# A change to a kernel

A Trainium2 kernel in raw Bass. Each change is traced through the code before it is run; then its result is given, and at the end why.

## The inputs

The reference program's inputs, by name, type and shape:

~~~text
x: float32 [2, 1024, 256]
ctx_768: float32 [2, 77, 192]
L0_attn_W_in: float32 [2064, 256]
L0_attn_b_in: float32 [2064]
L0_attn_in_ln_w: float32 [256]
L0_attn_in_ln_b: float32 [256]
L0_attn_W_out: float32 [256, 512]
L0_attn_out_ln_w: float32 [256]
L0_attn_out_ln_b: float32 [256]
L0_attn_smear_factor: float32 [16]
L0_attn_log_scale: float32 [16]
L0_xattn_Wq: float32 [256, 1024]
L0_xattn_Wk: float32 [192, 1024]
L0_xattn_Wv: float32 [192, 1024]
L0_xattn_Wout: float32 [1024, 256]
L0_xattn_bout: float32 [256]
L0_ffn_gate_w: bfloat16 [32, 256]
L0_ffn_bias: float32 [32]
L0_ffn_W1: bfloat16 [32, 256, 128]
L0_ffn_W3: bfloat16 [32, 256, 128]
L0_ffn_W2: bfloat16 [32, 128, 256]
L0_ffn_sw1: bfloat16 [128, 256]
L0_ffn_sw3: bfloat16 [128, 256]
L0_ffn_sw2: bfloat16 [256, 128]
L1_attn_Wq: float32 [256, 1024]
L1_attn_Wk: float32 [256, 256]
L1_attn_Wv: float32 [256, 256]
L1_attn_Wo: float32 [1024, 256]
L1_xattn_Wq: float32 [256, 256]
L1_xattn_bq: float32 [256]
L1_xattn_Wkv: float32 [512, 192]
L1_xattn_bkv: float32 [512]
L1_xattn_Wo: float32 [256, 256]
L1_xattn_bo: float32 [256]
L1_ffn_Ws1: float32 [256, 128]
L1_ffn_Ws2: float32 [128, 256]
L1_ffn_W1: float32 [8, 256, 128]
L1_ffn_W2: float32 [8, 128, 256]
L1_ffn_Wr: float32 [256, 8]
L2_attn_Wq: float32 [256, 256]
L2_attn_Wk: float32 [256, 256]
L2_attn_Wv: float32 [256, 256]
L2_attn_Wo: float32 [256, 256]
L2_xattn_Wq: float32 [256, 256]
L2_xattn_Wk: float32 [256, 192]
L2_xattn_Wv: float32 [256, 192]
L2_xattn_Wo: float32 [256, 256]
L2_xattn_bo: float32 [256]
L2_ffn_prototypes: float32 [32, 256]
L2_ffn_B: float32 [32, 16, 256]
L2_ffn_A: float32 [32, 256, 16]
L2_ffn_bias: float32 [32, 256]
L2_ffn_temp: float32 []
L3_attn_W_dq: float32 [128, 256]
L3_attn_W_uq: float32 [256, 128]
L3_attn_W_dkv: float32 [128, 256]
L3_attn_W_uk: float32 [256, 128]
L3_attn_W_uv: float32 [256, 128]
L3_attn_W_o: float32 [256, 256]
L3_xattn_g_x: float32 [256]
L3_xattn_b_x: float32 [256]
L3_xattn_g_c: float32 [192]
L3_xattn_b_c: float32 [192]
L3_xattn_Wq: float32 [256, 1024]
L3_xattn_Wk: float32 [192, 1024]
L3_xattn_Wv: float32 [192, 1024]
L3_xattn_Wo: float32 [1024, 256]
L3_ffn_ln_scale: float32 [256]
L3_ffn_ln_bias: float32 [256]
L3_ffn_attn_w: float32 [256, 256]
L3_ffn_attn_b: float32 [256]
L3_ffn_gate_w: float32 [8, 256]
L3_ffn_w1: float32 [8, 256, 1024]
L3_ffn_b1: float32 [8, 1024]
L3_ffn_w2: float32 [8, 1024, 256]
L3_ffn_b2: float32 [8, 256]
L3_ffn_next_w: float32 [256, 256]
L3_ffn_next_b: float32 [256]
~~~

## The kernel

This version passes the check below. Parts that the changes do not touch are left out, as marked.

~~~python
from contextlib import ExitStack, contextmanager
import concourse.bass as bass
from concourse import mybir
F32 = mybir.dt.float32
U32 = mybir.dt.uint32
BF16 = mybir.dt.bfloat16
ALU = mybir.AluOpType
ACT = mybir.ActivationFunctionType
AX = mybir.AxisListType
P = 128
D = 256
DC = D // P
# ... lines 13 to 45 left out
    def wait(self, at=None):
# ... lines 47 to 228 left out
def causal_units(dh):
    per = min(TB, 512 // dh)
# ... lines 231 to 241 left out
def cross_units(dh, keys, n_blocks):
# ... lines 243 to 255 left out
def attention(k, name, units, heads, dk, dh, qt, kt, v_all, o_all, kv_of=1, n_keys=N, key_rows=P):
# ... lines 257 to 260 left out
    U = len(units)
# ... lines 262 to 265 left out
    before = [sum(len(u.turns) for u in units[:i]) for i in range(U + 1)]
    G = before[-1]
    OG = units[-1].group + 1
    per = units[0].per
    with Phase(k, name) as ph:
# ... lines 271 to 273 left out
        vs = ph.sb("v", [key_rows, HB, nblk, dh]) if small else None
# ... lines 275 to 282 left out
        S = [k.ps[:, 0:2, :].rearrange("p b c -> p (b c)"), k.ps[:, 2:4, :].rearrange("p b c -> p (b c)")]
        TP = [k.ps[:, 4, :], k.ps[:, 5, :]]
        O = [k.ps[:, 6, :], k.ps[:, 7, :]]
        steps = [(p, u) for p in range(HB) for u in range(U)]
        W = HB * U
        def groups_before(n):
            return (n // U) * G + before[n % U]
        with nc.Block() as block:
            @block.sync
            def _(sp):
                with times(sp, turns) as t:
                    base = t * W
                    for p in range(HB):
                        sp.wait_ge(ph.s["values"], base + (p + 1) * U)
# ... lines 297 to 305 left out
            def _(pool):
                if not small:
                    return
                with times(pool, turns) as t:
                    for p in range(HB):
                        kh = t * HB + p if kv_of == 1 else (t * HB) // kv_of
                        pool.wait_ge(ph.s["values"], t * W + (p + 1) * U)
                        pool.sem_inc(ph.s["passed"], 1)
                        pool.tensor_copy(vs[:, p, :, :], v_all[0:key_rows, :, ds(kh * dh, dh)]).then_inc(v_ready[p], 1)
            @block.tensor
            def _(pe):
                pe.sem_inc(ph.s["values"], W)
                with times(pe, turns) as t:
                    base = t * W
                    def scores(n):
# ... lines 321 to 326 left out
                        s = S[n % 2]
# ... lines 328 to 346 left out
                    def values(n):
# ... lines 348 to 355 left out
                        for j, blocks in enumerate(u.values):
                            o = O[og % 2][:, (u.slot + j) * dh:(u.slot + j + 1) * dh]
# ... lines 358 to 370 left out
            def _(act):
                act.sem_inc(ph.s["exps"], 2)
                with times(act, turns) as t:
                    base = t * W
                    for n, (p, i) in enumerate(steps):
# ... lines 376 to 381 left out
                        for j, c0, c1 in u.exps:
                            ins = act.activation(probs[:, n % 2, c0:c1], S[n % 2][:, c0:c1], ACT.Exp,
# ... lines 384 to 386 left out
            def _(dve):
                dve.sem_inc(ph.s["moved"], 2)
                dve.sem_inc(ph.s["normed"], 2)
                with times(dve, turns) as t:
                    base = t * W
                    def maximum(n):
# ... lines 393 to 395 left out
                        if cross:
                            w = u.maxima[0][1]
                            src = S[n % 2][:, 0:GT * u.step].rearrange("p (j c) -> p j c", j=GT)[:, :, 0:w]
                            ins = dve.tensor_reduce(nmax[:, n % 2, 0:GT], src, AX.X, ALU.max, negate=True)
                        else:
                            ins = dve.tensor_reduce(nmax[:, n % 2, 0:1], S[n % 2][:, 0:u.maxima[0][1]], AX.X, ALU.max, negate=True)
# ... lines 402 to 412 left out
                    def norm(n):
# ... lines 414 to 423 left out
                        src = O[og % 2][:, 0:per * dh].rearrange("p (t d) -> p t d", d=dh)
                        h = t * HB + p
                        dst = o_all[:, tile0:tile0 + per, ds(h * dh, dh)]
                        dve.tensor_tensor(dst, src, rsum[:, og % 2, :, None].to_broadcast([P, per, dh]), ALU.mult).then_inc(ph.s["normed"], 1)
# ... lines 428 to 436 left out
class Stack:
    def __init__(self, dh, q_parts, k_parts, rows, max_rows, m0, m_row, m_chunk, q_fill=1.0):
        self.dh, self.q_parts, self.k_parts, self.rows, self.max_rows = dh, q_parts, k_parts, rows, max_rows
# ... lines 440 to 444 left out
QC = 512
# ... lines 446 to 457 left out
class Plan:
    def __init__(self, steps, key_rows, n_keys, lead, invert_at, spread_at):
# ... lines 460 to 462 left out
        self.first_unit = [sum(len(st.units) for st in steps[:s]) for s in range(len(steps) + 1)]
# ... lines 464 to 467 left out
    def lay(self, PR, C, ones):
        S = len(self.steps)
# ... lines 470 to 473 left out
        before = [add(it) for s in range(self.lead) for it in self.maxima(s)]
        for s, st in enumerate(self.steps):
            todo = self.maxima(s + self.lead) if s + self.lead < S else []
# ... lines 477 to 482 left out
            for n in range(self.first_unit[s], self.first_unit[s + 1]):
# ... lines 484 to 495 left out
        rest = [add(("spread", s, 0)) for s in range(S - self.spread_at, S)]
# ... lines 497 to 517 left out
class FirstSlot:
    def __init__(self, k, name, keep, plan, G, stack, q, kk, kv_of=1, q_pos=None, k_pos=None, side=None):
        self.plan, self.G, self.stack, self.q, self.kk, self.kv_of, self.q_pos, self.k_pos = plan, G, stack, q, kk, kv_of, q_pos, k_pos
# ... lines 521 to 523 left out
        self.ks = keep.enter_context(k.nc.sbuf_tensor(f"{name}_ks0", [P, self.KH, C, plan.n_keys], F16, **where))
# ... lines 525 to 529 left out
        pool.wait_ge(self.s["filled"], 1)
        pool.memset(self.qs[stack.m0:stack.m_row + 2, stack.m_chunk, :, :, :], stack.q_fill).then_inc(self.s["filled"], 1)
        pool.wait_ge(self.s["filled"], 2)
    def queries(self, sp):
        dh, G = self.stack.dh, self.G
        sp.wait_ge(self.s["filled"], 2)
        sp.sem_inc(self.s["loading"], 1)
        for c, r0, part in self.stack.q_parts:
            rows = self.q[part][0:G * dh].rearrange("(h d) n -> d h n", d=dh)
            for g in range(self.GB):
                sp.dma_start(self.qs[r0:r0 + dh, c, g, :, :], rows[:, :, g * QC:(g + 1) * QC]).then_inc(self.s["loaded"], 16)
    def keys(self, sp):
        dh = self.stack.dh
        sp.sem_inc(self.s["loading"], 1)
        for c, r0, part in self.stack.k_parts:
            rows = self.kk[part][0:self.KH * dh].rearrange("(h d) n -> d h n", d=dh)
            sp.dma_start(self.ks[r0:r0 + dh, :, c, :], rows[:, :, 0:self.plan.n_keys]).then_inc(self.s["loaded"], 16)
    def places(self, sp):
        sp.sem_inc(self.s["loading"], 1)
        for g in range(self.GB):
            rows = self.q_pos[0:self.G, :, g * QC:(g + 1) * QC]
            sp.dma_start(self.qs[99:102, 0, g, :, :], rows.rearrange("h r n -> r h n")).then_inc(self.s["loaded"], 16)
        sp.dma_start(self.ks[96:99, :, 0, :], self.k_pos[0:self.G, :, 0:T].rearrange("h r n -> r h n")).then_inc(self.s["loaded"], 16)
def packed_attention(k, name, plan, G, stack, q, kk, v_all, o_t, kv_of=1, q_pos=None, k_pos=None, gate=None, split=False, scratch=None, first=None):
    nc = k.nc
    dh = stack.dh
    MR = P // G
    own_sums = dh < MR
    C = len(stack.rows)
    R = stack.m_row
    GQ = QC // P
    KR = plan.key_rows
    KH = G if kv_of == 1 else 1
    steps, units = plan.steps, plan.units
    S, U = len(steps), len(units)
    PR = G // 2
    GB = T // QC
    LEAD, INV, SPR = plan.lead, plan.invert_at, plan.spread_at
    pairs = not own_sums and G == 2
    SR = P // 4
    SLOTS = 5 if split else 4 if pairs else 3
    LAG = 2 if split else 0
    FULL = 3
    def by_dve(n):
        return False
    def lows(n):
        return sum(not by_dve(m) for m in range(n + 1)), sum(by_dve(m) for m in range(n + 1))
    LOADS = LEAD // 2 + 2
    OWN = 1 if first else 0
    KEEP = SPR + 1
    RAW = SPR + 2
    TBS = S // 2
    YC = G * QC // P
    n_ld = len(stack.q_parts) * GB + len(stack.k_parts) + (GB + 1 if q_pos is not None else 0)
    items, before, beside, rest = plan.lay(PR, C, not own_sums)
    turned_at = {s: a + 1 for a, (what, s, i) in enumerate(items) if what == "turn"}
    spread_of = {s: a + 1 for a, (what, s, i) in enumerate(items) if what == "spread"}
    def parts_of(s):
# ... lines 588 to 595 stand in the diff
        adds.append(adds[-1] + PR + (units[n][1].off != units[n - 1][1].off))
    with Phase(k, name) as ph:
        qs = [first.qs if first and i == 0 else ph.sb(f"qs{i}", [P, C, GB, G, QC], F16) for i in range(LOADS)]
        ks = [first.ks if first and i == 0 else ph.sb(f"ks{i}", [P, KH, C, plan.n_keys], F16) for i in range(LOADS)]
        if first:
            ph.sems.extend(first.sems)
        in_scratch = FULL * G * QC
        probs = scratch[:, 0:in_scratch].rearrange("p (f g q) -> p f g q", g=G, q=QC) if split else ph.sb("probs", [P, SLOTS, G, QC])
        ph_hi, ph_lo = (ph.sb(n, [P, SLOTS, G, QC], F16) if split else None for n in ("p_hi", "p_lo"))
        v_hi, v_lo = (ph.sb(n, [P] + list(v_all.shape[1:]), F16) if split else None for n in ("v_hi", "v_lo"))
        nmax = ph.sb("nmax", [P, LEAD, 2, G, GQ])
        masked = wide_mask = None
        if in_reduce:
            masked, wide_mask = ph.sb("masked", [P, 3 if own_sums else 2, QC], BF16), ph.sb("wide_mask", [P, QC], BF16)
        mh, ml = ph.sb("mh", [G * GQ, LEAD, P], F16), ph.sb("ml", [G * GQ, LEAD, P], F16)
        o_raw = ph.sb("o_raw", [P, RAW, QC])
        both = ph.sb("both", [P, G, QC]) if paired else None
        sums = None if own_sums else scratch[:, in_scratch:in_scratch + 2 * QC].rearrange("p (i q) -> p i q", q=QC) if split else ph.sb("sums", [P, 2, QC])
        ones = None if own_sums else ph.sb("ones", [P, SR], F16 if split else F32)
        y_col, r_col = ph.sb("y_col", [P, 2, KEEP, YC]), ph.sb("r_col", [P, KEEP, YC])
        r_parts = ph.sb("r_parts", [P, 2, KEEP, YC], F16)
        r_row = ph.sb("r_row", [P, KEEP, QC], F16)
        spread = ph.sb("spread", [P, P], F16)
        ph.sems_of("cleared zeroed k_filled q_filled a_done maxed merged split b_done exps values evac recips inverted loading gated c_ld joined v_upper v_lower low_pool low_dve mask_ready added totaled")
        ld = [ph.sem(f"ld{i}") for i in range(LOADS)]
        m_ld = [ph.sem(f"m_ld{i}") for i in range(LEAD)]
        y_ld = [ph.sem(f"y_ld{i}") for i in range(KEEP)]
        r_ld = [ph.sem(f"r_ld{i}") for i in range(KEEP)]
        SA = [k.ps[:, i, :] for i in ((0, 1, 7) if own_sums else (0, 1))]
        NSA = len(SA)
        SB = [k.ps[0:KR, 2 + 2 * i:4 + 2 * i, :] for i in range(2)]
        X = [k.ps[:, 6, :], k.ps[:, 6, :]]
        Y = k.ps[:, 7, :]
        NX = 1
        s_ = ph.s
        EV = 1 if own_sums else 2
        n_clear = 1 if own_sums else 2
        with nc.Block() as block:
            @block.sync
            def _(sp):
                def load(tb):
                    st = steps[2 * tb]
                    slot = tb % LOADS
                    if tb >= LOADS:
                        sp.wait_ge(s_["b_done"], PR * plan.first_unit[2 * (tb - LOADS) + 2])
                    else:
                        sp.wait_ge(s_["k_filled"], slot + 1 - OWN)
                        sp.wait_ge(s_["q_filled"], slot + 1 - OWN)
                    h0, b = st.heads[0], st.batch
                    sp.sem_inc(s_["loading"], 1)
                    hk = h0 // kv_of
                    for c, r0, part in stack.q_parts:
                        rows = q[part][h0 * dh:(h0 + G) * dh].rearrange("(h d) n -> d h n", d=dh)
                        for g in range(GB):
                            sp.dma_start(qs[slot][r0:r0 + dh, c, g, :, :], rows[:, :, b * T + g * QC:b * T + (g + 1) * QC]).then_inc(ld[slot], 16)
                    for c, r0, part in stack.k_parts:
                        rows = kk[part][hk * dh:(hk + KH) * dh].rearrange("(h d) n -> d h n", d=dh)
                        sp.dma_start(ks[slot][r0:r0 + dh, :, c, :], rows[:, :, b * plan.n_keys:(b + 1) * plan.n_keys]).then_inc(ld[slot], 16)
                    if q_pos is not None:
                        for g in range(GB):
                            rows = q_pos[h0:h0 + G, :, b * T + g * QC:b * T + (g + 1) * QC]
                            sp.dma_start(qs[slot][99:102, 0, g, :, :], rows.rearrange("h r n -> r h n")).then_inc(ld[slot], 16)
                        sp.dma_start(ks[slot][96:99, :, 0, :], k_pos[h0:h0 + G, :, b * T:(b + 1) * T].rearrange("h r n -> r h n")).then_inc(ld[slot], 16)
                def maximum_rows(s):
                    st = steps[s]
                    sp.wait_ge(s_["maxed"], turned_at[s])
                    for i, m in enumerate((mh, ml)):
                        sp.dma_start(qs[(s // 2) % LOADS][R + i:R + i + 1, stack.m_chunk, st.q0 // QC, :, :], m[:, s % LEAD, :]).then_inc(m_ld[s % LEAD], 16)
                sp.dma_start(spread[:], k.a["c_spread"][0 if G == 4 else 1]).then_inc(s_["c_ld"], 16)
                for tb in range(OWN, min(LOADS, TBS)):
# ... lines 666 to 687 stand in the diff
            def _(pool):
                for i in range(OWN, LOADS):
                    pool.memset(ks[i][stack.m0:R + 2, :, stack.m_chunk, :], 1.0).then_inc(s_["k_filled"], 1)
                    pool.wait_ge(s_["k_filled"], i + 1 - OWN)
                    pool.memset(qs[i][stack.m0:R + 2, stack.m_chunk, :, :, :], stack.q_fill).then_inc(s_["q_filled"], 1)
                    pool.wait_ge(s_["q_filled"], i + 1 - OWN)
                pool.memset(r_row[:], 0.0).then_inc(s_["cleared"], 1)
                if not own_sums:
                    pool.wait_ge(s_["cleared"], 1)
                    pool.memset(ones[:], 1.0).then_inc(s_["cleared"], 1)
                pool.wait_ge(s_["cleared"], n_clear)
                if split:
                    pool.wait_ge(s_["v_upper"], 1)
                    pool.tensor_tensor(v_lo[:], v_all[:], v_hi[:], ALU.subtract).then_inc(s_["v_lower"], 1)
                    for n, (s, u) in enumerate(units):
                        w = QC - u.off
                        if not by_dve(n):
                            pool.wait_ge(s_["exps"], n + 1)
                            pool.tensor_tensor(ph_lo[:, n % SLOTS, :, 0:w], probs[:, n % FULL, :, 0:w], ph_hi[:, n % SLOTS, :, 0:w], ALU.subtract).then_inc(s_["low_pool"], 1)
                    return
                def gated(s):
                    st = steps[s]
                    pool.wait_ge(s_["evac"], EV * s + 1)
                    b0 = st.batch * T + st.q0
                    raw = o_raw[:, s % RAW, :]
                    pool.tensor_tensor(raw, raw, gate[:, st.turn, b0:b0 + QC], ALU.mult).then_inc(s_["gated"], 1)
                if paired:
                    for n in range(1, U, 2):
                        s, u = units[n]
                        d = u.off - units[n - 1][1].off
                        a_, b_ = probs[:, (n - 1) % SLOTS, :, :], probs[:, n % SLOTS, :, :]
                        w = QC - u.off
                        if n >= 2:
                            pool.wait_ge(s_["totaled"], n // 2)
                        pool.wait_ge(s_["exps"], PR * n)
                        if d:
                            pool.tensor_copy(both[:, :, 0:d], a_[:, :, 0:d]).then_inc(s_["added"], 1)
                        for pr in range(PR):
                            heads = slice(2 * pr, 2 * pr + 2)
                            pool.wait_ge(s_["exps"], PR * n + pr + 1)
                            pool.tensor_tensor(both[:, heads, d:d + w], a_[:, heads, d:d + w], b_[:, heads, 0:w], ALU.add).then_inc(s_["added"], 1)
                        if s and n == plan.first_unit[s] + 1:
# ... lines 730 to 736 stand in the diff
                        if own_sums:
                            pool.dma_start(y_col[:, 0, s % KEEP, :], o_raw[dh:P:MR, s % RAW, :]).then_inc(y_ld[s % KEEP], 16)
                        for half in range(0 if own_sums else parts_of(s)):
                            pool.dma_start(y_col[:, half, s % KEEP, :], sums[half * G * SR:(half + 1) * G * SR:SR, s % 2, :]).then_inc(y_ld[s % KEEP], 16)
                        if gate is not None:
                            b0 = st.batch * T + st.q0
                            raw = o_raw[:, s % RAW, :]
                            pool.tensor_tensor(raw, raw, gate[:, st.turn, b0:b0 + QC], ALU.mult).then_inc(s_["gated"], 1)
                    s = n - INV + 1
                    if s >= 0:
                        pool.wait_ge(s_["recips"], s + 1)
                        for x in range(2):
                            pool.dma_start(r_row[x * G:(x + 1) * G, s % KEEP, :], r_parts[:, x, s % KEEP, :]).then_inc(r_ld[s % KEEP], 16)
            @block.tensor
            def _(pe):
                def item(a):
                    what, s, i = items[a]
                    st = steps[s]
                    slot = (s // 2) % LOADS
                    sa = SA[a % NSA]
                    if what == "max":
                        if i == 0 and s % 2 == 0:
                            if first and s == 0:
                                pe.wait_ge(first.s["loaded"], 16 * n_ld)
                            else:
                                pe.wait_ge(ld[slot], 16 * n_ld * (s // 2 // LOADS + (0 if first and slot == 0 else 1)))
                        if a >= NSA:
                            pe.wait_ge(s_["maxed"], a - NSA + 1)
                        f = st.firsts[i]
                        for j in range(f.n):
                            col = j * f.step
                            q0 = (f.tile + j) * P
                            ins = pe.matmul(sa[:, col:col + f.w], qs[slot][0:stack.max_rows, 0, st.q0 // QC, f.p, q0:q0 + P],
                                            ks[slot][0:stack.max_rows, f.p if KH > 1 else 0, 0, f.key:f.key + f.w], start=True, stop=in_reduce or not f.masked)
                        if f.masked and not in_reduce:
                            ins = pe.matmul(sa[:, f.w - P:f.w], k.ident_b[:], k.mask[:], start=False, stop=True)
                    elif what == "turn":
                        pe.wait_ge(s_["maxed"], a)
                        if st.merge:
                            pe.wait_ge(s_["merged"], plan.merges[s + 1])
                        ins = pe.transpose(sa[0:G * GQ, 0:P], nmax[:, s % LEAD, 0, :, :].rearrange("p g t -> p (g t)"), k.ident[:])
                    else:
                        pe.wait_ge(s_["maxed"], a - NSA + 1)
                        pe.wait_ge(r_ld[s % KEEP], 32 * (s // KEEP + 1))
                        if s == 0:
                            pe.wait_ge(s_["cleared"], n_clear)
                            pe.wait_ge(s_["c_ld"], 16)
                        ins = pe.matmul(sa, spread[:], r_row[:, s % KEEP, :], start=True, stop=True)
                    ins.then_inc(s_["a_done"], 1)
                def scores(n, pr):
                    s, u = units[n]
                    st = steps[s]
                    slot = (s // 2) % LOADS
                    if u.first and pr == 0:
                        pe.wait_ge(m_ld[s % LEAD], 32 * (s // LEAD + 1))
                    w = QC - u.off
                    x = n * PR + pr
                    if x >= 2:
                        pe.wait_ge(s_["exps"], x - 1)
                    for half in range(2):
                        p = 2 * pr + half
                        for d, r in enumerate(stack.rows):
                            ins = pe.matmul(SB[x % 2][:, half, 0:w], ks[slot][0:r, p if KH > 1 else 0, d, u.key:u.key + KR],
# ... lines 800 to 803 left out
                def values(n):
                    s, u = units[n]
                    w = QC - u.off
                    if split:
# ... lines 808 to 816 left out
                        for t, (v, p_part) in enumerate(terms):
                            for p, h in enumerate(steps[s].heads):
                                ins = pe.matmul(X[0][p * MR:(p + 1) * MR, u.off:QC], v[:, u.vb, (h // kv_of) * MR:(h // kv_of + 1) * MR], p_part[:, n % SLOTS, p, 0:w],
# ... lines 820 to 822 left out
                    if u.first and s >= NX:
                        pe.wait_ge(s_["evac"], EV * (s - 1) + 1 if paired else EV * (s - NX + 1))
                    for p, h in enumerate(steps[s].heads):
                        v = v_all[:, u.vb, (h // kv_of) * MR:(h // kv_of + 1) * MR]
                        ins = pe.matmul(X[s % 2][p * MR:(p + 1) * MR, u.off:QC], v, probs[:, n % SLOTS, p, 0:w], start=u.first, stop=u.last)
                    if own_sums or paired:
                        ins.then_inc(s_["values"], 1)
                def pair_totals(n):
                    s, u = units[n - 1]
                    pe.wait_ge(s_["added"], adds[n // 2 + 1])
                    if n == 1:
                        pe.wait_ge(s_["cleared"], n_clear)
# ... lines 835 to 839 left out
                def totals(n):
                    s, u = units[n]
                    if n == 0:
                        pe.wait_ge(s_["cleared"], n_clear)
# ... lines 844 to 852 left out
                    n0 = plan.first_unit[s]
                    halves = parts_of(s)
                    if (n - n0) % halves < halves - 1:
                        return
                    for m in range(n - halves + 1, n + 1):
                        u, w = units[m][1], QC - units[m][1].off
                        half = (m - n0) % halves
                        for p in range(G):
                            r0 = (half * G + p) * SR
                            ins = pe.matmul(Y[r0:r0 + SR, u.off:QC], ones[:], probs[:, m % SLOTS, p, 0:w], start=m - n0 < halves, stop=u.last or m + halves >= plan.first_unit[s + 1])
                        ins.then_inc(s_["values"], 1)
                for a in before:
                    item(a)
                for pr in range(PR):
                    scores(0, pr)
                for n in range(U):
                    for pr in range(PR):
                        if n + 1 < U:
                            scores(n + 1, pr)
                        for a in beside[n][pr]:
                            item(a)
                    done = range(n, n + 1)
                    if split:
                        done = range(n - LAG - 1, n - LAG + 1) if n % 2 and n > LAG else ()
                    for m in done:
                        values(m)
                    for a in beside[n][PR]:
                        item(a)
                    for m in done if not own_sums and not paired else ():
                        totals(m)
                    if paired and n % 2 == 0 and n:
                        pair_totals(n - 1)
                    for a in beside[n][PR + 1]:
                        item(a)
                for n in range(U - LAG, U):
                    values(n)
                    totals(n)
                if paired:
                    pair_totals(U - 1)
                for a in rest:
                    item(a)
            @block.scalar
            def _(act):
                def evacuate(s):
                    act.wait_ge(s_["values"], plan.first_unit[s + 1])
                    if s >= RAW:
                        act.wait_ge(s_["maxed"], spread_of[s - RAW])
                    act.activation(o_raw[:, s % RAW, :], X[s % 2], ACT.Copy).then_inc(s_["evac"], 1)
                    if not paired:
                        evacuate_sums(s)
                def evacuate_sums(s):
                    if not own_sums:
                        if paired:
                            act.wait_ge(s_["totaled"], plan.first_unit[s + 1] // 2)
                        if s >= 2:
                            act.wait_ge(y_ld[(s - 2) % KEEP], y_full[s - 2])
                        act.activation(sums[:, s % 2, :], Y, ACT.Copy).then_inc(s_["evac"], 1)
                if KR < P:
                    act.wait_ge(s_["zeroed"], 1)
                if split:
                    act.activation(v_hi[:], v_all[:], ACT.Copy).then_inc(s_["v_upper"], 1)
# ... lines 914 to 920 stand in the diff
                        if n >= FULL:
                            lows_pool, lows_dve = lows(n - FULL)
                            if by_dve(n - FULL):
                                act.wait_ge(s_["low_dve"], lows_dve)
                            else:
                                act.wait_ge(s_["low_pool"], lows_pool)
                        act.wait_ge(s_["b_done"], n + 1)
                        act.activation(ph_hi[:, n % SLOTS, :, 0:w], SB[n % 2][:, :, 0:w], ACT.Exp)
                        act.activation(probs[:, n % FULL, :, 0:w], SB[n % 2][:, :, 0:w], ACT.Exp).then_inc(s_["exps"], 1)
                        continue
                    if n >= SLOTS:
                        act.wait_ge(s_["values"], n - SLOTS + 1)
                        if paired:
                            act.wait_ge(s_["added"], adds[(n - SLOTS) // 2 + 1])
                    for pr in range(PR):
                        x = n * PR + pr
                        act.wait_ge(s_["b_done"], x + 1)
                        act.activation(probs[0:KR, n % SLOTS, 2 * pr:2 * pr + 2, 0:w], SB[x % 2][:, :, 0:w], ACT.Exp).then_inc(s_["exps"], 1)
                    if u.first and s:
                        evacuate(s - 1)
                    if paired and s and n == plan.first_unit[s] + 1:
                        evacuate_sums(s - 1)
                evacuate(S - 1)
                if paired:
                    evacuate_sums(S - 1)
            @block.vector
            def _(dve):
                def item(a):
                    what, s, i = items[a]
                    st = steps[s]
                    sa = SA[a % NSA]
                    dve.wait_ge(s_["a_done"], a + 1)
                    if what == "max":
                        f = st.firsts[i]
                        src = sa[:, 0:f.w] if f.n == 1 else sa[:, 0:f.n * f.step].rearrange("p (t m) -> p t m", m=f.step)[:, :, 0:f.w]
                        high = nmax[:, s % LEAD, f.chunk, f.p, f.tile:f.tile + f.n]
                        if f.masked and in_reduce:
                            dve.tensor_tensor_reduce(out=masked[:, a % NSA, 0:f.w], in0=src, in1=wide_mask[:, QC - f.w:QC], scale=-1.0, scalar=3e38,
                                                     op0=ALU.add, op1=ALU.min, accum_out=high).then_inc(s_["maxed"], 1)
                        else:
                            dve.tensor_reduce(high, src, AX.X, ALU.max, negate=True).then_inc(s_["maxed"], 1)
                        if st.merge and i == len(st.firsts) - 1:
                            dve.wait_ge(s_["maxed"], a + 1)
                            both = [nmax[:, s % LEAD, c, :, :] for c in range(2)]
                            dve.tensor_tensor(both[0], both[0], both[1], ALU.min).then_inc(s_["merged"], 1)
                    elif what == "turn":
                        if s >= LEAD:
                            dve.wait_ge(m_ld[s % LEAD], 32 * (s // LEAD))
                        dve.tensor_copy(mh[:, s % LEAD, :], sa[0:G * GQ, 0:P]).then_inc(s_["split"], 1)
                        dve.wait_ge(s_["split"], s + 1)
                        dve.tensor_tensor(ml[:, s % LEAD, :], sa[0:G * GQ, 0:P], mh[:, s % LEAD, :], ALU.subtract).then_inc(s_["maxed"], 1)
                    else:
                        b0 = st.batch * T + st.q0
                        dve.wait_ge(s_["gated"] if gate is not None else s_["evac"], s + 1 if gate is not None else EV * s + 1)
                        dve.tensor_tensor(o_t[:, st.turn, b0:b0 + QC], sa, o_raw[:, s % RAW, :], ALU.mult).then_inc(s_["maxed"], 1)
                def invert(s):
                    dve.wait_ge(y_ld[s % KEEP], y_full[s])
                    y = y_col[:, 0, s % KEEP, :]
                    if parts_of(s) == 2:
                        dve.tensor_tensor(y, y, y_col[:, 1, s % KEEP, :], ALU.add).then_inc(s_["joined"], 1)
                        dve.wait_ge(s_["joined"], join[s + 1])
                    r, hi, lo = r_col[:, s % KEEP, :], r_parts[:, 0, s % KEEP, :], r_parts[:, 1, s % KEEP, :]
                    dve.reciprocal(r, y).then_inc(s_["inverted"], 1)
                    dve.wait_ge(s_["inverted"], 2 * s + 1)
                    dve.tensor_scalar(hi, r, RAISE, None, ALU.mult).then_inc(s_["inverted"], 1)
                    dve.wait_ge(s_["inverted"], 2 * s + 2)
                    dve.scalar_tensor_tensor(out=lo, in0=r, scalar=RAISE, in1=hi, op0=ALU.mult, op1=ALU.subtract).then_inc(s_["recips"], 1)
                if KR < P:
                    dve.memset(probs[HALF:P], 0.0).then_inc(s_["zeroed"], 1)
                if in_reduce:
                    dve.memset(wide_mask[:, 0:QC - P], 0.0).then_inc(s_["mask_ready"], 1)
                    dve.tensor_copy(wide_mask[:, QC - P:QC], k.mask[:]).then_inc(s_["mask_ready"], 1)
                    dve.wait_ge(s_["mask_ready"], 2)
                for a in before:
                    item(a)
                for n in range(U):
                    for part in beside[n]:
                        for a in part:
                            item(a)
                    if split and by_dve(n):
                        w = QC - units[n][1].off
                        dve.wait_ge(s_["exps"], n + 1)
# ... lines 1003 to 1010 stand in the diff
    nc = k.nc
    with Phase(k, name) as ph:
        tail_bias = ph.sb("bias", [P, D]) if bias is not None else None
        own = [ph.sb("ln_w", [P, D]), ph.sb("ln_b", [P, D])] if pre else None
        tail = Tail(ph, x_in, tail_bias, own)
        w = ph.sb("w", [P, FC, D])
        ph.sems_of("w_ld")
        n_ld = 16 * (1 + (bias is not None) + 2 * bool(pre))
        Y = [k.ps[:, b:b + 2, :].rearrange("p b (t d) -> p (b t) d", d=D) for b in (2, 6)]
        tail.y_of = lambda g: Y[g % 2]
        with nc.Block() as block:
            @block.sync
            def _(sp):
                sp.dma_start(w[:], weight_rows(wo)).then_inc(ph.s["w_ld"], 16)
                tail.load(sp, 0)
                if bias is not None:
                    sp.dma_start(tail_bias[:], bias).then_inc(ph.s["w_ld"], 16)
                if pre:
                    sp.dma_start(own[0][:], pre[0]).then_inc(ph.s["w_ld"], 16)
                    sp.dma_start(own[1][:], pre[1]).then_inc(ph.s["w_ld"], 16)
                for g in range(1, NG):
                    tail.load(sp, g)
            @block.tensor
            def _(pe):
                pe.wait_ge(ph.s["w_ld"], n_ld)
                for g in range(NG):
                    after(pe, ph.s["r_done"], max(g - 1, 0))
                    for t in range(GT):
                        tile = (g * GT + t) * P
                        for c in range(FC):
                            ins = pe.matmul(Y[g % 2][:, t, :], o_t[:, c, tile:tile + P], w[:, c, :], start=c == 0, stop=c == FC - 1)
                    ins.then_inc(ph.s["y_ready"], 1)
                    if g:
                        tail.tensor(pe, g - 1)
                tail.tensor(pe, NG - 1)
            @block.scalar
            def _(act):
                for g in range(NG):
                    tail.scalar(act, g)
            @block.vector
            def _(dve):
                dve.wait_ge(ph.s["w_ld"], n_ld)
                for g in range(NG):
                    tail.vector(dve, g)
def turn_out(k, name, o_t, dh, MR, x_in):
    nc = k.nc
    FC = o_t.shape[1]
    with Phase(k, name) as ph:
        tail = Tail(ph, x_in)
        y = k.ps[:, 0:4, :].rearrange("p t (h r) -> p t h r", r=MR)[:, :, :, 0:dh]
        tail.y_of = lambda g: y
        tail.tp = k.ps[:, 4:6, :]
        tail.by_head = dh
        with nc.Block() as block:
            @block.sync
            def _(sp):
                for g in range(NG):
                    tail.load(sp, g)
# ... lines 1069 to 1235 left out
def l0_self_attention(k, x_in, x_out):
    nc, a = k.nc, k.a
    H, E = 16, 512
    DH = E // H
# ... lines 1240 to 1243 left out
    with ExitStack() as keep:
        v_all = keep.enter_context(nc.sbuf_tensor("l0_v_all", [P, NT, E], F32))
        gate = k.res[:, 0:EC * N].rearrange("p (c n) -> p c n", n=N)
        plan = causal_plan(H, 4)
        early = FirstSlot(k, "l0a", keep, plan, 4, STACK_32, qt, kt, q_pos=q_pos, k_pos=k_pos)
# ... lines 1249 to 1425 left out
        with nc.sbuf_tensor("l0_o_t", [P, EC, N], F32) as o_t:
            packed_attention(k, "l0a", plan, 4, STACK_32, qt, kt, v_all, o_t, q_pos=q_pos, k_pos=k_pos, gate=gate, first=early)
# ... lines 1428 to 1623 left out
def l0_cross_to_l1_self_attention(k, x_in, x_out):
    nc, a = k.nc, k.a
    H, KV, DH = 16, 4, 64
# ... lines 1627 to 1629 left out
    with ExitStack() as keep:
        v_all = keep.enter_context(nc.sbuf_tensor("l1_v_all", [P, NT, FK], F32, side="right"))
        plan = causal_plan(H, 2, 3)
        early = FirstSlot(k, "l1a", keep, plan, 2, STACK_64, qt, kt, kv_of=H // KV, side="right")
# ... lines 1634 to 1660 left out
        with nc.sbuf_tensor("l1_o_t", [P, FQ // P, N], F32) as o_t:
            packed_attention(k, "l1a", plan, 2, STACK_64, qt, kt, v_all, o_t, kv_of=H // KV, split=True, first=early, scratch=k.xtr.rearrange("p c n -> p (c n)"))
# ... lines 1663 to 1678 left out
def l3_self_attention(k, x_in, x_out):
    nc, a = k.nc, k.a
    H, DH = 16, 16
    qt, kt = halves_of(k, "l3_q", D), halves_of(k, "l3_k", D)
    with ExitStack() as keep:
        MR = 2 * DH
        v_all = keep.enter_context(nc.sbuf_tensor("l3_v_all", [P, NT, H * MR], F32))
        o_t = keep.enter_context(nc.sbuf_tensor("l3_o_t", [P, H * MR // P, N], F32))
        by_head = v_all[:].rearrange("p t (h r) -> p t h r", r=MR)
        k_eff = keep.enter_context(nc.sbuf_tensor("l3_k_eff", [P, 1, D], F32))
        v_eff = keep.enter_context(nc.sbuf_tensor("l3_v_eff", [P, 1, D], F32))
        with Phase(k, "l3e") as ph:
# ... lines 1691 to 1695 left out
            with nc.Block() as block:
# ... lines 1697 to 1702 left out
                def _(pool):
                    pool.memset(by_head[:, :, :, DH:MR], 1.0).then_inc(ph.s["padded"], 1)
# ... lines 1705 to 1722 left out
        plan = causal_plan(H, 4)
        early = FirstSlot(k, "l3a", keep, plan, 4, STACK_16, qt, kt)
# ... lines 1725 to 1736 left out
        packed_attention(k, "l3a", plan, 4, STACK_16, qt, kt, v_all, o_t, first=early)
        turn_out(k, "l3o", o_t, DH, MR, None)
def context(k, name, kt, v_all, F, wk, wv, bk=None, bv=None, norm=None, pad=None):
# ... lines 1740 to 1744 left out
    with Phase(k, name) as ph:
# ... lines 1746 to 1763 left out
        split = isinstance(kt, dict)
        his, los = (ph.sb("his", [P, FC, NM], F16), ph.sb("los", [P, FC, NM], F16)) if split else (None, None)
        ph.sems_of("hi_done lo_done ld chain sd_ready turned cols prods k_moved v_moved k_st padded cleared v_cleared")
        bank = [k.ps[:, 0, :], k.ps[:, 1, :]]
        n_v = B * (F // W)
        with nc.Block() as block:
# ... lines 1770 to 1781 left out
            def _(pool):
                for t in (cb, wkb, wvb):
                    pool.memset(t[CR:P, :], 0.0).then_inc(ph.s["cleared"], 1)
                pool.wait_ge(ph.s["cleared"], 3)
                pool.memset(v_all[CR:P], 0.0).then_inc(ph.s["v_cleared"], 1)
            @block.tensor
            def _(pe):
                pe.wait_ge(ph.s["cleared"], 3)
# ... lines 1790 to 1869 left out
def cross_attention(k, name, H, DH, wq, wk, wv, wo, scale, bq=None, bk=None, bv=None, bo=None,
# ... lines 1871 to 1880 left out
    with ExitStack() as keep:
        G = 4 if DH <= 32 else 2
# ... lines 1883 to 1888 left out
        if stack:
            plan = context_plan(H, G)
            early = FirstSlot(k, f"{name}a", keep, plan, G, stack, qt, kt)
# ... lines 1892 to 1911 left out
        if stack:
            packed_attention(k, f"{name}a", plan, G, stack, qt, kt, v_all, o_t, first=early)
# ... lines 1914 to 1917 left out
def cross_operators(k, name, H, DH, shared, m_all, vp, wqt, wk, wv, wo, scale, norm=None, columns=None):
# ... lines 1919 to 1924 left out
    with Phase(k, name) as ph:
# ... lines 1926 to 1941 left out
        ph.sems_of("k_ld v_ld q_ld o_ld cleared chain sd_ready turned cols prods by_act by_dve vp_st")
# ... lines 1943 to 1949 left out
        with nc.Block() as block:
# ... lines 1951 to 1966 left out
            def _(pool):
                for t in (cb[CR:P, :], wks[CR:P, 1, :], wvs[CR:P, 1, :]):
                    pool.memset(t, 0.0).then_inc(ph.s["cleared"], 1)
            @block.tensor
            def _(pe):
                pe.wait_ge(ph.s["cleared"], 3)
# ... lines 1973 to 2096 left out
        k, s_, b = self.k, self.s, g % 2
# ... lines 2098 to 2112 left out
        k, s_, b, ch = self.k, self.s, g % 2, self.chain
# ... lines 2114 to 2152 left out
        self.before, self.before_b, self.ones = ph.sb("before", [P, P]), ph.sb("before_b", [P, P], BF16), ph.sb("ones", [P, P], BF16)
# ... lines 2154 to 2262 left out
def cross_rows(k, name, H, shared, m_all, vp, xq, bo=None, keep=None):
# ... lines 2264 to 2272 left out
    with Phase(k, name) as ph:
# ... lines 2274 to 2287 left out
        ph.sems_of("zeroed cleared scored maxed exps recips normed turned moved_d moved_a y_ready r_done counted chain ve_ready sd_ready rs_ready xn_ready xn_turned xts_ready "
                   "b_ld v_ld xin_ready")
        S = k.ps[:, 0:3, :].rearrange("p b c -> p (b c)")
# ... lines 2291 to 2293 left out
        s_ = ph.s
        with nc.Block() as block:
            @block.sync
            def _(sp):
# ... lines 2298 to 2302 left out
                if router:
# ... lines 2304 to 2306 left out
                    for c in range(rows.shape[0]):
                        sp.dma_start(rows[c], zeros[:]).then_inc(s_["cleared"], 16)
# ... lines 2309 to 2311 left out
            def _(pool):
# ... lines 2313 to 2317 left out
                for t in range(NT):
# ... lines 2319 to 2325 left out
                    if router and t == 2 * GT:
                        pool.wait_ge(s_["cleared"], 16 * (SLOTS0 // (2 * P)))
# ... lines 2328 to 2338 left out
            def _(pe):
                def scores(t):
# ... lines 2341 to 2343 left out
                    for d in range(DC):
                        for c, w in pieces:
                            ins = pe.matmul(S[:, c:c + w], xs[:, d, t * P:(t + 1) * P], m_all[:, d, i, c:c + w], start=d == 0, stop=d == DC - 1)
# ... lines 2347 to 2410 left out
            def _(act):
                def exps(t):
# ... lines 2413 to 2416 left out
                    for h in range(H):
                        ins = act.activation(probs[:, t % 2, h * KS:(h + 1) * KS], S[:, h * KS:(h + 1) * KS], ACT.Exp, bias=nmax[:, t % 2, h:h + 1],
# ... lines 2419 to 2447 left out
            def _(dve):
                ch = Count(dve, s_["chain"], 0, 0)
                def maxima(t):
                    dve.wait_ge(s_["scored"], t + 1)
                    dve.tensor_reduce(nmax[:, t % 2, :], S[:, 0:CW].rearrange("p (h m) -> p h m", m=KS), AX.X, ALU.max, negate=True).then_inc(s_["maxed"], 1)
# ... lines 2453 to 2467 left out
                def invert(t):
                    dve.wait_ge(s_["exps"], t + 1)
                    if t >= 2:
                        dve.wait_ge(s_["normed"], t - 1)
                    dve.reciprocal(rinv[:, t % 2, :], sums[:, t % 2, :]).then_inc(s_["recips"], 1)
# ... lines 2473 to 2494 left out
                invert(0)
                for n in range(1, NT + 1):
# ... lines 2497 to 2500 left out
                    if n < NT:
                        invert(n)
# ... lines 2503 to 2522 left out
def l0_cross_attention(k, route):
    a = k.a
    H, DH = 8, 128
# ... lines 2526 to 2622 left out
def experts(k, name, E, acc, gates, xt_all, w1, w2, w3=None, half=False):
    nc = k.nc
    I = P
# ... lines 2626 to 2628 left out
    with Phase(k, name) as ph:
# ... lines 2630 to 2635 left out
        ph.sems_of("x_hi x_lo h_done sl_ready hid_ready loading hid_hi hid_lo y_done added cleared")
# ... lines 2637 to 2642 left out
        LEAD = 2
# ... lines 2644 to 2647 left out
        with nc.Block() as block:
# ... lines 2649 to 2659 left out
            def _(pool):
                pool.memset(acc[:], 0.0).then_inc(ph.s["cleared"], 1)
# ... lines 2662 to 2669 left out
            def _(pe):
# ... lines 2671 to 2694 left out
                for i in range(LEAD):
                    hidden(0, i)
                for e, n in turns(pe):
                    for i in range(NG * n):
                        if n == 2 or i + LEAD < NG:
                            hidden(e, i + LEAD)
# ... lines 2701 to 2720 left out
            def _(dve):
# ... lines 2722 to 2728 left out
                dve.wait_ge(ph.s["cleared"], 1)
# ... lines 2730 to 2740 left out
                for i in range(LEAD):
                    hidden(0, i)
                for e, n in turns(dve):
# ... lines 2744 to 2752 left out
                    for i in range(NG * n):
                        if n == 2 or i + LEAD < NG:
                            hidden(e, i + LEAD)
                        add(i)
def routed_experts(k, name, route):
    nc = k.nc
    E, K, I = E0, K0, P
# ... lines 2760 to 2762 left out
    with Phase(k, name) as ph:
# ... lines 2764 to 2777 left out
        H = [k.ps[:, 2 + i, :].rearrange("p (m n) -> p m n", n=CAP0) for i in range(2)]
# ... lines 2779 to 2781 left out
        s_ = ph.s
# ... lines 2783 to 2990 left out
        s_ = ph.s
# ... lines 2992 to 3485 left out
~~~

## The check

Each version is built for the chip and then run in the instruction-level simulator with its race detector on. The run must end, and the outputs must be finite and agree with the reference within bounds. A version can fail by a data race, a semaphore race, a deadlock, NaN or inf, wrong values, a read of memory that it has not written, or a refusal by the build. The simulator fills memory that was never written with NaN and refuses most reads of bytes that still belong to an earlier tile. The race detector takes semaphore waits and drains, with what follows from them, as order. Queue order serves between TensorE's matmuls and transposes, except in the row-tile case below; on another engine it does not order a compute instruction's write after an earlier compute instruction's read, whatever the distance. It also counts as data races, when nothing orders them, two engines on one PSUM bank and 32-partition quadrant, reads included; two matmuls from different row tiles of one tiling mode into one bank and quadrant; and two Pool instructions in which different Q7 cores both read or both write the same 16 partitions, the cores being counted from each operand's start partition. A wait on an engine's compute instruction covers its earlier compute instructions. Most reads of SBUF or PSUM bytes last written under another tensor's name are refused, padding included.

## Change 1, to the kernel above

~~~diff
--- before.py
+++ after.py
@@ -588,8 +588,11 @@
         return 2 if split or pairs and len(steps[s].units) % 2 == 0 and all(u.off == 0 for u in steps[s].units[0:2]) else 1
     y_full = [16 * sum(parts_of(j) for j in range(s % KEEP, s + 1, KEEP)) for s in range(S)]
     join = [sum(parts_of(j) == 2 for j in range(s)) for s in range(S + 1)]
-    invert_after = [[s for s in range(S) if s + INV < S and plan.first_unit[s + INV + 1] - 1 == n] for n in range(U)]
+    turn_over = LAG + 1
+    at_unit = [plan.first_unit[s + 2] + 1 if split and s + 2 < S else plan.first_unit[s + INV + 1] - 1 if s + INV < S and not split else U for s in range(S)]
+    invert_after = [[s for s in range(S) if at_unit[s] == n] for n in range(U)]
     paired = not own_sums and G == 4
+    by_sp = split or paired or KR == P
     in_reduce = plan.key_rows == P
     adds = [0]
     for n in range(1, U, 2):
@@ -666,22 +669,24 @@
                     load(tb)
                 def sum_columns(s):
                     sp.wait_ge(s_["evac"], EV * (s + 1))
-                    for half in range(parts_of(s)):
+                    if own_sums:
+                        sp.dma_start(y_col[:, 0, s % KEEP, :], o_raw[dh:P:MR, s % RAW, :]).then_inc(y_ld[s % KEEP], 16)
+                    for half in range(0 if own_sums else parts_of(s)):
                         sp.dma_start(y_col[:, half, s % KEEP, :], sums[half * G * SR:(half + 1) * G * SR:SR, s % 2, :]).then_inc(y_ld[s % KEEP], 16)
                 def inverse_row(s):
                     sp.wait_ge(s_["recips"], s + 1)
                     for x in range(2):
                         sp.dma_start(r_row[x * G:(x + 1) * G, s % KEEP, :], r_parts[:, x, s % KEEP, :]).then_inc(r_ld[s % KEEP], 16)
                 for s in range(S):
-                    if (split or paired) and s > LEAD:
+                    if by_sp and s > LEAD:
                         sum_columns(s - LEAD - 1)
                     maximum_rows(s)
-                    if (split or paired) and s > LEAD:
+                    if by_sp and s > LEAD:
                         inverse_row(s - LEAD - 1)
                     tb = (s - LEAD - 1) // 2 + LOADS
                     if s >= LEAD and s % 2 and tb < TBS:
                         load(tb)
-                for s in range(S - LEAD - 1, S) if split or paired else ():
+                for s in range(S - LEAD - 1, S) if by_sp else ():
                     sum_columns(s)
                     inverse_row(s)
             @block.gpsimd
@@ -730,7 +735,7 @@
                             gated(s - 1)
                     gated(S - 1)
                     return
-                for n in range(S + INV - 1):
+                for n in range(0 if by_sp else S + INV - 1):
                     if n < S:
                         s, st = n, steps[n]
                         pool.wait_ge(s_["evac"], EV * (s + 1))
@@ -914,7 +919,7 @@
                 for n, (s, u) in enumerate(units):
                     w = QC - u.off
                     if split:
-                        if n - plan.first_unit[s] == LAG and s:
+                        if n - plan.first_unit[s] == turn_over and s:
                             evacuate(s - 1)
                         if n >= SLOTS:
                             act.wait_ge(s_["values"], n - SLOTS + 1)
@@ -1003,8 +1008,9 @@
                         dve.tensor_tensor(ph_lo[:, n % SLOTS, :, 0:w], probs[:, n % FULL, :, 0:w], ph_hi[:, n % SLOTS, :, 0:w], ALU.subtract).then_inc(s_["low_dve"], 1)
                     for s in invert_after[n]:
                         invert(s)
-                for s in range(max(S - INV, 0), S):
-                    invert(s)
+                for s in range(S):
+                    if at_unit[s] == U:
+                        invert(s)
                 for a in rest:
                     item(a)
 def project_columns(k, name, o_t, FC, wo, x_in, bias=None, pre=None):
~~~

### Trace

1. The hunks, in order.
 - Setup: `turn_over = LAG + 1`; a new `at_unit` list fixes where DVE inverts; `by_sp = split or paired or KR == P`.
 - SP: `sum_columns` gains an `own_sums` branch (`o_raw` into `y_col`, `y_ld`). The guards around `sum_columns` and `inverse_row` (`r_parts` into `r_row`, `r_ld`) widen to `by_sp`.
 - Pool: the loop that issued these DMAs runs zero trips when `by_sp` holds.
 - ACT, split only: `evacuate(s - 1)` moves from unit offset 2 to offset 3 (banks 6 and 7, `evac`).
 - DVE: the tail inverts every s with `at_unit[s] == U`.

2. Which calls change path. l0a has G = 4, dh = 32, MR = 32, so `own_sums` is false and `paired` is true: SP already carried its DMAs. l1a is split: likewise. l3a has G = 4, dh = 16, MR = 32, so `own_sums` is true and `paired` false. It uses `causal_plan(H, 4)`, and the `3 if own_sums else 2` in `masked`, allocated only under `in_reduce` (`plan.key_rows == P`), fits a causal own-sums call with KR = P. So l3a moves from Pool to SP. A context plan with KR < P and own sums stays on Pool.

3. Split evacuation: can offset 3 be missed or hang? A causal step over 512 queries needs at least 4 key blocks of 128, so offset 3 exists, on the plan's evident shape. Let f = `first_unit[s]`, a multiple of 4, with LAG = 2 and PR = 1. At odd n, PE runs `values(n-3)` and `values(n-2)`, so unit f-1 is finished at PE n = f+1. ACT at n = f+3 waits for `values` to reach f, which is met there. PE at n = f+3 issues scores(f+4), needing `exps` >= f+3, which ACT gave at unit f+2 before evacuating. Then values(f) may wait for `evac`, which ACT issues ahead of exps(f+3). No cycle appears.

4. Split inversion. invert(s) now sits at `first_unit[s + 2] + 1`. Its `y_ld` comes from sum_columns(s), after the evacuation in step s+1 at unit 3, which precedes step s+2. With a lead of 2, SP issues sum_columns(s) on trip s+3, after maximum_rows(s+2) (turned in step s) and inverse_row(s-1) (inverted in step s+1). Spread of s lies `spread_at` steps later; a spread within unit 0 or 1 of step s+2 would block DVE ahead of its own invert. The lines of `lay` that place spreads are left out, so this remains possible but unsupported. In the tail, s = S-2 and S-1 carry U and each is inverted once, before `rest`.

5. l3a, loop order on SP: can maximum_rows now hang behind inverse_row? For non-split calls `at_unit` equals the old formula, and its U entries are the old tail range. l0a, with the same plan arguments, already used this SP order. l3a evacuates at the first unit of the next step, one unit sooner than the paired sums do. maximum_rows(s) precedes inverse_row(s-LEAD-1), so PE has score rows through step s while that inverse is awaited. No hang is indicated.

6. l3a, `y_col` and `o_raw`. sum_columns(0) waits `evac` >= 1 with EV = 1, then copies o_raw[16:128:32], 4 partitions of 512, into 128 by 16: 2048 elements each side. A plain fp32 copy is legal on the SP queue. Reuse of `y_col[s % KEEP]` follows inverse_row(s-KEEP), where SP waited `recips`, after DVE read the column. ACT's rewrite of `o_raw` waits for `maxed` at `spread_of[s - RAW]`, after `r_ld`, `recips` and `y_ld`. Both are closed.

7. l3a, `r_row`: who writes it, and in what order? Pool writes all of it: `pool.memset(r_row[:], 0.0).then_inc(s_["cleared"], 1)`. Then `pool.wait_ge(s_["cleared"], n_clear)`, n_clear = 1, stood in front of the Pool DMA into `r_row[x * G:(x + 1) * G, ...]`. That wait is still on Pool, but the DMA has left for SP. `inverse_row` on SP has only `sp.wait_ge(s_["recips"], s + 1)`. Does anything behind `recips` carry `cleared`?

8. Tracing backwards for s = 0: `recips` 1 comes from DVE invert(0), which waits `y_ld`; that comes from SP, which waited `evac` 1; ACT waited `values` at `first_unit[1]`; PE increments `values` in `values(n)`. PE waits on `cleared` in three printed places: `pair_totals` at n == 1 (paired only), `totals` at n == 0 (neither paired nor own sums, or split), and the spread item with s == 0. The first two do not run in l3a: `done if not own_sums and not paired` empties the totals loop. This is the link that covered l0a and l1a.

9. The third place, spread of 0, comes after `pe.wait_ge(r_ld[...], 32)`, hence after the DMA in question, and cannot order it. Do the loads help? SP waits `k_filled` and `q_filled` up to LOADS - OWN; those Pool memsets precede the `r_row` memset, and a wait covers earlier instructions, not later ones. The `first` semaphores are earlier still. ACT's `zeroed` wait needs KR < P and is a DVE increment. DVE's `mask_ready` is its own. The few omitted lines in `scores` and `values` sit around matmul arguments and the exps wait; no printed line there names `cleared`.

10. So in l3a the SP DMA into `r_row` rows 0 to 7 and Pool's memset of the same bytes are two writes with no semaphore path between them. The Trainium skill says the engines are independent processors that synchronize only through semaphores, and that unsynchronized access to one memory is a hazard. In time the memset very probably finishes long before, so values would come out right, but the race detector counts semaphore order, not distance.

11. Weighing: the split changes show no cycle on the printed lines, and a spread-placement hang is only conjecture. The unordered Pool memset against the SP write of `r_row` holds on every schedule, provided l3a's key rows are P. A data-race report in l3a is the forecast.

Verdict before the run: it fails with a data race (chance of passing: 8 in 100).

### Result

The version failed with a data race.

~~~text
RaceCondition: Single-core race (core 0)
WRITE(l3a_r_row) without proper synchronization with prior op WRITE(l3a_r_row) which is Pool instruction #672, but this WRITE is only synchronized with Pool instructions through #671. The current op is SDMA packets on HWDGE queue of SP (qSPDynamicHW) engines 0,1,2,3 (#1121 on engine 0).
Prior Instruction I-24943 :  PL Memset wait:S[l3a_q_filled]>=2 out=[dt.float16@l3a_r_row_set:[[1536, 128], [1, 1536]]] mode=Const constant=0  update:S[l3a_cleared]++1
Current Instruction I-24750 :  SP DMACopy wait:S[l3a_recips]>=1 out=[dt.float16@l3a_r_row_set:[[1536, 4], [16, 32], [1, 16]]] in=[dt.float16@l3a_r_parts_set:[[96, 128], [1, 1], [1, 16]]] queue=qSPDynamicHW mode=Copy oob_is_err=True cce_op=AluOpType.bypass single_packet=False ant_dge_precooked=False  update:S[l3a_r_ld0]+=16
~~~

## Trying a fix

Steps 7 to 10 found it. Pool #672 is the `r_row` memset that raises `l3a_cleared`; SP's DMA of `r_parts` into `r_row`, waiting only `l3a_recips` >= 1, reaches Pool through #671. SP needs `cleared` before its first `inverse_row`, the only writer moved off Pool.

~~~diff
--- before.py
+++ after.py
@@ -675,4 +675,6 @@
                         sp.dma_start(y_col[:, half, s % KEEP, :], sums[half * G * SR:(half + 1) * G * SR:SR, s % 2, :]).then_inc(y_ld[s % KEEP], 16)
                 def inverse_row(s):
+                    if s == 0:
+                        sp.wait_ge(s_["cleared"], n_clear)
                     sp.wait_ge(s_["recips"], s + 1)
                     for x in range(2):
~~~

SP's wait for `n_clear` puts both halves of the first `r_row` DMA, and all later ones on SP, after Pool's memset. Pool reaches that memset without waiting for SP, and nothing lowers `cleared`, so no cycle arises; with `n_clear` 2 the wait is satisfied too. Reuse of `y_col` and `o_raw` looks closed. The remaining risk is a second fault that this race hid, in l3a or in the split timing of l1a. Chance of passing: 86 in 100.

The patched version passed the check.

The run confirms that the wait closes the race, and the check finds no second fault in l3a or l1a; the version was not run on a chip. It cures the fault and keeps the whole change. In l0a and l1a the wait is redundant, since PE's totals already carry `cleared`. Placing it once before SP's loop over `s` would also order the writes, earlier than needed. "the only writer moved off Pool" is false as worded: the `y_col` DMA moved too; `inverse_row` is the only moved writer of `r_row`.

## Why change 1 failed

The deciding rule is the Trainium skill's (big picture): engines run in parallel and synchronize only through semaphores. Before the change, `pool.wait_ge(s_["cleared"], n_clear)` protected l3a's row copies because they followed it on the same Pool queue.

On a chip a late memset could zero reciprocals already stored. The memset is probably long done by then, but nothing enforces it (not run).

The trace in hindsight. The forecast of a data race in l3a was right. Steps 7 to 9 decided it, and they hold.

Step 2 inferred l3a's key rows from printed hints, the plan's lines being left out, and the message confirms it, since l3a's copy runs on SP. Steps 3 and 4 assumed step lengths and the lead, which left-out lines set, and step 4 left the spread placement open. The patched version keeps those split edits and ended, so step 4's possible hang does not occur in the simulator.

To carry over. When a DMA moves from one engine's queue to another, list the waits that stood before it on the old queue, initializing memsets included. For each configuration that takes the new path, check that a semaphore chain still reaches it.
